# A change to a kernel

A Trainium2 kernel in Tile. Each change is traced through the code before it is run; then its result is given, and at the end why.

## The inputs

From the reference program:

~~~python
kernel_name = 'mk_decoder_postln_d2_seqx_r4_b2f78e'
~~~

The reference program's inputs, by name, type and shape:

~~~text
x: float32 [4, 1024, 256]
ctx_1024: float32 [4, 154, 256]
mask_BxS2_bk0: bool [4, 154]
L0_attn_w_in: float32 [768, 256]
L0_attn_b_in: float32 [768]
L0_attn_w_out: float32 [256, 256]
L0_attn_b_out: float32 [256]
L0_xattn_Wq: float32 [1024, 256]
L0_xattn_bq: float32 [1024]
L0_xattn_Wk: float32 [1024, 256]
L0_xattn_bk: float32 [1024]
L0_xattn_Wv: float32 [1024, 256]
L0_xattn_bv: float32 [1024]
L0_xattn_Wo: float32 [256, 1024]
L0_xattn_bo: float32 [256]
L0_ffn_w1: float32 [1024, 256]
L0_ffn_conv_w: float32 [1024, 1, 3]
L0_ffn_conv_b: float32 [1024]
L0_ffn_w2: float32 [256, 1024]
L1_attn_W_query: float32 [256, 256]
L1_attn_W_key: float32 [256, 256]
L1_attn_W_value: float32 [256, 256]
L1_xattn_Wq: float32 [256, 256]
L1_xattn_bq: float32 [256]
L1_xattn_Wkv: float32 [256, 512]
L1_xattn_bkv: float32 [512]
L1_xattn_Wo: float32 [256, 256]
L1_xattn_bo: float32 [256]
L1_ffn_W_r: float32 [256, 256]
L1_ffn_W_k: float32 [256, 256]
L1_ffn_W_v: float32 [256, 256]
L1_ffn_mu_r: float32 [256]
L1_ffn_mu_k: float32 [256]
~~~

## The kernel

This version passes the check below. Parts that the changes do not touch are left out, as marked.

~~~python
from contextlib import ExitStack
import concourse.bass as bass
import concourse.tile as tile
from concourse import mybir
from concourse.masks import make_causal_mask, make_identity
from concourse._compat import with_exitstack
F32 = mybir.dt.float32
BF16 = mybir.dt.bfloat16
U8 = mybir.dt.uint8
AF = mybir.ActivationFunctionType
ALU = mybir.AluOpType
AX = mybir.AxisListType
PSUM = bass.MemoryType.PSUM
P = 128
NB = 4
S = 1024
E = 256
LK = 154
NC = S // P
# ... lines 20 to 22 left out
RND = 12582912.0
@with_exitstack
def decoder_kernel(ctx: ExitStack, tc: tile.TileContext, a: dict, out: bass.AP):
    nc = tc.nc
    ctx.enter_context(nc.allow_non_contiguous_dma(reason="small strided parameter loads"))
    const = ctx.enter_context(tc.tile_pool(name="const", bufs=1))
    xpool = ctx.enter_context(tc.tile_pool(name="x", bufs=1))
    small = ctx.enter_context(tc.tile_pool(name="small", bufs=6))
# ... lines 31 to 35 left out
    def load(src, shape, tag, dtype=F32, pool=None):
        t = (pool or wpool).tile(shape, dtype, tag=tag, name=tag)
        nc.sync.dma_start(out=t, in_=src)
        return t
# ... lines 40 to 46 left out
        return load(src.partition_broadcast(P), [P, src.shape[0]], tag, pool=pool)
    xs = []
# ... lines 49 to 54 left out
        xs.append(xpool.tile([P, NC, E], F32, tag=f"x{b}", name=f"x{b}"))
# ... lines 56 to 72 left out
    ident = const.tile([P, P], F32, tag="ident", name="ident")
    make_identity(nc, ident)
    ident_bf = const.tile([P, P], BF16, tag="ident_bf", name="ident_bf")
# ... lines 76 to 89 left out
    def layernorm(b, dst=None, c0=0, n=NC, scalar=False):
        xb = xs[b][:, c0 : c0 + n, :]
# ... lines 92 to 113 left out
    def self_attention(wk, pss, psa):
        def pe(ins):
            tc.keep_in_program_order(ins)
        def mm(o, l, r, start, stop):
            pe(nc.tensor.matmul(o, l, r, start=start, stop=stop))
        def bank():
            return pss.tile([P, 512], F32, tag="s", name="s")
# ... lines 121 to 139 left out
        vts, nmps, nmts = [], [], []
# ... lines 141 to 155 left out
        events = []
        def at(when, f, *args):
            events.append((when, len(events), f, args))
        xTs, ons, sts, qss, pts, accs, ots = {}, {}, {}, {}, {}, {}, {}
        def x_transposed(b, e, q):
            if (e, q) == (0, 0):
                xTs[b] = wk.tile([P, 2, S], F32, tag="xT", name="xT", bufs=1)
            t = bank()
            for j in range(4):
                pe(nc.tensor.transpose(
                    t[:, j * P : (j + 1) * P], xs[b][:, 4 * q + j, e * P : (e + 1) * P], ident
                ))
            (nc.vector.tensor_copy, nc.scalar.copy)[e](xTs[b][:, e, q * 512 : (q + 1) * 512], t)
# ... lines 169 to 278 left out
        def b_unit(s, i, pair):
# ... lines 280 to 282 left out
            rows = [slice(64 * pair + 32 * g, 64 * pair + 32 * g + 32) for g in range(2)]
# ... lines 284 to 315 left out
        def weighted(s, i):
            b, t4 = divmod(s, 4)
            qh, pieces = b_sets[i]
            first, last = i in (0, 3), i in (2, 9)
# ... lines 320 to 333 left out
            if last:
                if qh == 0:
                    ots[s] = wk.tile([P, S], F32, tag="ot", name="ot")
                nc.scalar.copy(ots[s][:, qh * 512 : (qh + 1) * 512], acc)
        def normalised(s, i):
            b, t4 = divmod(s, 4)
            if t4 == 0 and i == 0:
                ons[b] = wk.tile([P, NC, E], F32, tag="on", name="on", bufs=1)
            ot = ots[s]
            c0 = 4 * i
            on = ons[b][:, :, t4 * 64 : (t4 + 1) * 64].rearrange("p c (g d) -> p c g d", g=4)
# ... lines 345 to 349 left out
            rs = small.tile([P, 4, 4], F32, tag="rs8", name="rs8", bufs=2)
# ... lines 351 to 357 left out
        def turned_back(b, e, q):
            if (e, q) == (0, 0):
                ots[b, "n"] = wk.tile([P, 2, S], F32, tag="onT", name="onT", bufs=1)
            t = bank()
            for j in range(4):
                pe(nc.tensor.transpose(
                    t[:, j * P : (j + 1) * P], ons[b][:, 4 * q + j, e * P : (e + 1) * P], ident
                ))
            nc.scalar.copy(ots[b, "n"][:, e, q * 512 : (q + 1) * 512], t)
        def out_projected(b, i):
            onT = ots[b, "n"]
            t = bank()
            for j in range(2):
                c = 2 * i + j
                for e in range(2):
                    mm(
                        t[:, j * E : (j + 1) * E],
                        onT[:, e, c * P : (c + 1) * P],
                        l0a_wo[:, e, :],
# ... lines 377 to 383 stand in the diff
            xb = xs[b][:, 2 * i : 2 * i + 2, :]
            nc.vector.scalar_tensor_tensor(xb, y, 0.0, xb, ALU.max, ALU.add)
            nc.vector.scalar_tensor_tensor(xb, y, 0.0, xb, ALU.min, ALU.add)
            if i % 2:
                layernorm(b, None, 2 * i - 2, 4)
        T = 20
        for b in range(NB):
            t0 = 4 * b * T
            for i in range(4):
                q, e = divmod(i, 2)
                if b:
                    at(t0 - 2 * T + (3.5, 7.5, 9.5, 11.5)[i], x_transposed, b, e, q)
                else:
                    at(-60 + i + q, x_transposed, b, e, q)
                at(t0 + (i // 2 - 1) * T + (3.5, 7.5)[i % 2], values, b, i)
                at(t0 + 5 * T + 3.5 + 4 * i, turned_back, b, e, q)
                at(t0 + (i // 2 + 7) * T + (11.5, 15.5)[i % 2] if b < 3 else t0 + 6 * T + i, out_projected, b, i)
        for i in range(2 * NB):
# ... lines 402 to 422 left out
        for s in range(4 * NB + 1):
# ... lines 424 to 430 left out
            if s > 0:
                at(s * T + 19, together, *[(b_unit, s - 1, 9, pair) for pair in range(2)])
        for _, _, f, args in sorted(events, key=lambda e: e[:2]):
            f(*args)
    with (
        tc.tile_pool(name="l0a", bufs=2, reuse_waits="tile") as wk,
        tc.tile_pool(name="ps_l0a", bufs=7, space=PSUM, reuse_waits="tile") as pss,
        tc.tile_pool(name="ps_l0o", bufs=1, space=PSUM, reuse_waits="tile") as psa,
    ):
        self_attention(wk, pss, psa)
    first_weights.close()
    more_weights = ExitStack()
    xwpool = more_weights.enter_context(tc.tile_pool(name="xw2", bufs=1, reuse_waits="tile"))
    l0x_wo = load_kxn("L0_xattn_wo", "xw3", xwpool)
    quantised = {}
    for name, c in (("L0_ffn_w1", 2), ("L0_ffn_w2", 8)):
        quantised[name] = (
# ... lines 448 to 485 stand in the diff
            nc.vector.tensor_reduce(asum, w, AX.X, ALU.add, apply_absolute_value=True)
            t = bank()
            pe(nc.tensor.matmul(t[:, 0:1], ones, asum, start=True, stop=True))
            wq, mean = quantised[name]
            nc.vector.tensor_scalar(mean, t[:, 0:1], 1.0 / (P * 2048), 1e-5, ALU.mult, ALU.max)
            sc = small.tile([P, 1], F32, tag="wsc", name="wsc")
            nc.vector.reciprocal(sc, mean)
            nc.vector.tensor_scalar(w, w, sc, RND, ALU.mult, ALU.add)
            nc.vector.tensor_scalar(w, w, RND, 1.0, ALU.subtract, ALU.min)
# ... lines 495 to 501 stand in the diff
                    t[:, j * P : (j + 1) * P], xs[b][:, 4 * q + j, e * P : (e + 1) * P], ident
                ))
            (nc.vector.tensor_copy, nc.scalar.copy)[e](xTs[b][:, e, q * 512 : (q + 1) * 512], t)
# ... lines 505 to 512 stand in the diff
                o = t[:, j // 2, (j % 2) * 256 : (j % 2) * 256 + LK]
# ... lines 514 to 531 stand in the diff
            for e in range(2):
                for g in range(4):
                    mm(
                        t[KR * g : KR * g + LR, :256].rearrange("p (t d) -> p t d", d=64),
                        ctxT[:, b, e, P:], wv[:, e, g], e == 0, e == 1,
                    )
# ... lines 538 to 544 stand in the diff
            b, qh, t4 = s // 8, s // 4 % 2, s % 4
            if i == 0:
                qts[s] = wk.tile([P, 2, 512], F32, tag="qt", name="qt")
            t = bank()
            t8 = 2 * t4 + i
            for e in range(2):
                mm(t, l0x_wq[:, e, t8 * P : (t8 + 1) * P], xTs[b][:, e, qh * 512 : qh * 512 + 512], e == 0, e == 1)
            nc.vector.tensor_scalar(qts[s][:, i, :], t, l0x_bq[:, t8 : t8 + 1], 0.125, ALU.add, ALU.mult)
        def scores(s, j):
            b, t4 = s // 8, s % 4
            t = slot().rearrange("p g (i n) -> p g i n", i=2)[:, :, :, :LK]
# ... lines 556 to 562 stand in the diff
            nc.vector.tensor_reduce(nmx.rearrange("p i g -> p g i"), t, AX.X, ALU.max, negate=True)
            u = wk.tile([P, 4, LK], F32, tag="u", name="u", bufs=3)
            for i in range(2):
                for g in range(2):
                    nc.scalar.activation(
                        u[:, 2 * i + g, :], t[:, g, i, :], AF.Exp,
                        bias=nmx[:, i, g : g + 1], accum_out=ssum[:, i, g : g + 1],
                    )
            nc.vector.reciprocal(rs, ssum)
            p = ps[(4 * s + j) % 5]
            rs = rs.rearrange("p i g -> p (i g)")
            for h in range(4):
                nc.gpsimd.tensor_scalar(
                    p[:, h * P : (h + 1) * P], u[:, h, :P], rs[:, h : h + 1], 1.0, ALU.mult, ALU.mult
                )
            nc.gpsimd.tensor_tensor(
                p[:, 4 * P :].rearrange("p (h n) -> p h n", h=4)[:, :, :LR],
                u[:, :, P:],
                rs.unsqueeze(2).to_broadcast([P, 4, LR]),
                ALU.mult,
            )
        def turned(s, j):
            if j == 0:
                pts[s] = wk.tile([P, 4, 512], F32, tag="pt", name="pt")
                prs[s] = wk.tile([P, 512], F32, tag="pr", name="pr")
            p = ps[(4 * s + j) % 5]
            t = bank()
            for h in range(4):
                pe(nc.tensor.transpose(t[:, h * P : (h + 1) * P], p[:, h * P : (h + 1) * P], ident))
            nc.vector.tensor_copy(pts[s][:, :, j * P : (j + 1) * P], t.rearrange("p (h n) -> p h n", h=4))
            t = bank()
            pe(nc.tensor.transpose(t[:, :P], p[:, 4 * P :], ident))
            nc.scalar.copy(prs[s][:, j * P : (j + 1) * P], t[:, :P])
        def weighted(s, i):
            b, t4 = s // 8, s % 4
# ... lines 598 to 607 stand in the diff
            c = 4 * qh + k
            for t8 in range(8):
                ot = ots[8 * b + 4 * qh + t8 // 2, t8 % 2]
                mm(t[:, :E], ot[:, k * P : (k + 1) * P], l0x_wo[:, t8, :], t8 == 0, t8 == 7)
# ... lines 612 to 656 stand in the diff
    l1x_w = load_kxn("L1_xattn_wqkv", "qkv")
    l1x_bq = load(a["L1_xattn_bq"], [P, 2], "bq")
    l1x_bk = load(a["L1_xattn_bk"], [P, 4], "bk")
    l1x_bv = load(a["L1_xattn_bv"], [P, 2], "bv")
    l1x_wo = load_kxn("L1_xattn_wo", "wo")
    l1x_bo = load_bcast("L1_xattn_bo", "bo")
    wr = load_kxn("L1_ffn_W_r", "fw1")
# ... lines 664 to 909 stand in the diff
        def mm(o, l, r, start, stop):
            pe(nc.tensor.matmul(o, l, r, start=start, stop=stop))
        def bank():
            return pss.tile([P, 512], F32, tag="s", name="s")
        LR = LK - P
        KR = 32
        bq4 = wk.tile([P, 2], F32, tag="bq4", name="bq4", bufs=1)
        nc.vector.tensor_scalar(bq4, l1x_bq, 0.25, None, ALU.mult)
# ... lines 918 to 921 left out
        nc.vector.tensor_reduce(
            row16, ident.rearrange("p (g r) -> p g r", g=4)[:, :, 16], AX.X, ALU.add
# ... lines 924 to 930 left out
        vts, vrs, krs, nmts = [], [], [], []
        for i in range(2):
# ... lines 933 to 936 left out
            vr = wk.tile([P, 4, P], F32, tag=f"vr{i}", name=f"vr{i}", bufs=1)
# ... lines 938 to 952 left out
        events = []
        def at(when, f, *args):
            events.append((when, len(events), f, args))
        xTs, bos, mfs, ons, kts, sts, qss, pts, ots = {}, {}, {}, {}, {}, {}, {}, {}, {}
# ... lines 957 to 969 left out
        def x_transposed(b, e, q):
            if (e, q) == (0, 0):
                xTs[b] = wk.tile([P, 2, S], F32, tag="xT", name="xT", bufs=1)
            t = bank()
            for j in range(4):
                pe(nc.tensor.transpose(
                    t[:, j * P : (j + 1) * P], xs[b][:, 4 * q + j, e * P : (e + 1) * P], ident
                ))
            (nc.vector.tensor_copy, nc.scalar.copy)[e](xTs[b][:, e, q * 512 : (q + 1) * 512], t)
        def keys(b, i):
            if i == 0:
                kts[b] = wk.tile([P, 4, LK], F32, tag="kt", name="kt")
            kt = kts[b]
            t = bank()
            for j in range(2):
                t4 = 2 * i + j
# ... lines 986 to 997 left out
            for g in range(4):
                rows = slice(32 * g, 32 * g + 32)
                nc.gpsimd.tensor_copy(krs[b % 2][rows, tiles, KR * g : KR * g + LR], kt[rows, tiles, P:])
        def values(b):
            t = bank()
            wv = l1x_w[:, :, 768 : 768 + E]
            for e in range(2):
                mm(t[:, :E], ctxT[:, b, e, :P], wv[:, e, :], e == 0, e == 1)
            nc.scalar.copy(vts[b % 2][:, :, 0:16], t[:, :E].rearrange("p (h d) -> p h d", h=H))
# ... lines 1007 to 1024 left out
        def queries(i, q):
            b, h = divmod(i, 2)
            if q == 0:
                sts[i] = wk.tile([P, S], F32, tag="sq", name="sq", bufs=1)
            t = bank()
            cols = slice(q * 512, (q + 1) * 512)
            for e in range(2):
                mm(t, l1x_w[:, e, h * P : (h + 1) * P], xTs[b][:, e, cols], e == 0, e == 1)
            nc.scalar.activation(sts[i][:, cols], t, AF.Identity, bias=bq4[:, h : h + 1], scale=0.25)
# ... lines 1034 to 1079 left out
            p = pts[s, qh, 4] = wk.tile([P, 512], F32, tag="pr", name="pr", bufs=3)
            nc.scalar.activation(p, t, AF.Exp)
        def weighted(s, qh):
            b, t4 = divmod(s, 4)
            acc = psa.tile([P, 512], F32, tag="o", name="acc")
            for g in range(4):
                mm(
                    acc[32 * g : 32 * g + 32, :], vts[b % 2][:, 4 * t4 + g, :], pts.pop((s, qh, g)),
                    True, False,
                )
            mm(acc, vrs[b % 2][:, t4, :], pts.pop((s, qh, 4)), False, True)
            if qh == 0:
                ots[s] = wk.tile([P, S], F32, tag="ot", name="ot")
            nc.scalar.copy(ots[s][:, qh * 512 : (qh + 1) * 512], acc)
# ... lines 1094 to 1096 left out
                ons[b] = wk.tile([P, NC, E], F32, tag="on", name="on", bufs=1)
# ... lines 1098 to 1112 left out
        def turned(b, e, q):
            if (e, q) == (0, 0):
                ots[b, "n"] = wk.tile([P, 2, S], F32, tag="xT", name="onT", bufs=1)
            t = bank()
            for j in range(4):
                pe(nc.tensor.transpose(
                    t[:, j * P : (j + 1) * P], ons[b][:, 4 * q + j, e * P : (e + 1) * P], ident
                ))
            nc.scalar.copy(ots[b, "n"][:, e, q * 512 : (q + 1) * 512], t)
# ... lines 1122 to 1187 left out
        T = 20
# ... lines 1189 to 1228 left out
        for _, _, f, args in sorted(events, key=lambda e: e[:2]):
            f(*args)
    with (
        tc.tile_pool(name="l1x", bufs=2, reuse_waits="tile") as wk,
        tc.tile_pool(name="ps_l1x", bufs=7, space=PSUM, reuse_waits="tile") as pss,
        tc.tile_pool(name="ps_l1y", bufs=1, space=PSUM, reuse_waits="tile") as psa,
# ... lines 1235 to 1249 left out
    w, bias = i["L0_attn_w_in"].T, i["L0_attn_b_in"]
    o["L0_attn_wqkv"] = w
    for n, key in enumerate(("bq", "bk")):
# ... lines 1253 to 1256 left out
    for key in ("q", "k", "v", "o"):
# ... lines 1258 to 1263 left out
    for key in ("query", "key"):
# ... lines 1265 to 1274 left out
    for key in ("W_r", "W_k", "W_v"):
# ... lines 1276 to 1278 left out
    for key in (
        "L0_attn_bq", "L0_attn_bk", "L0_attn_bv", "L0_xattn_bq", "L0_xattn_bk", "L0_xattn_bv", "L1_xattn_bq", "L1_xattn_bk", "L1_xattn_bv",
    ):
# ... lines 1282 to 1287 left out
    arrays, args = {}, {}
    for name, v in _laid_out(inputs).items():
        arrays[f"in_{name}_dram"] = v
        args[name] = nc.dram_tensor(
            f"in_{name}_dram", v.shape, mybir.dt.from_np(v.dtype), kind="ExternalInput"
        ).ap()
# ... lines 1294 to 1298 left out
~~~

## The check

Each version is built for the chip and then run in the instruction-level simulator with its race detector on. The run must end, and the outputs must be finite and agree with the reference within bounds. A version can fail by a data race, a semaphore race, a deadlock, NaN or inf, wrong values, a read of memory that it has not written, or a refusal by the build. The simulator fills memory that was never written with NaN and refuses most reads of bytes that still belong to an earlier tile. Tile gives a tile its slot at its first write; tiles of one tag take their slots in the order in which the code first writes them, while other ready work may be reordered; a deadlock over slots is found when the kernel is built. The race detector takes semaphore waits and drains, with what follows from them, as order. Queue order serves between TensorE's matmuls and transposes, except in the row-tile case below; on another engine it does not order a compute instruction's write after an earlier compute instruction's read, whatever the distance. It also counts as data races, when nothing orders them, two engines on one PSUM bank and 32-partition quadrant, reads included; two matmuls from different row tiles of one tiling mode into one bank and quadrant; and two Pool instructions in which different Q7 cores both read or both write the same 16 partitions, the cores being counted from each operand's start partition. A wait on an engine's compute instruction covers its earlier compute instructions. Most reads of SBUF or PSUM bytes last written under another tensor's name are refused, padding included.

## Change 1, to the kernel above

~~~diff
--- before.py
+++ after.py
@@ -377,7 +377,7 @@
                         e == 0,
                         e == 1,
                     )
-            y = wk.tile([P, 2, E], F32, tag="y0", name="y0", bufs=1)
+            y = wk.tile([P, 2, 512], F32, tag="p", name="y0", bufs=6)[:, :, :E]
             nc.vector.tensor_tensor(
                 y, t.rearrange("p (c n) -> p c n", c=2), bo2.unsqueeze(1).to_broadcast([P, 2, E]), ALU.add
             )
@@ -448,38 +448,43 @@
             fpool.tile([P, c, 2048 // c], BF16, tag=name, name=name),
             fpool.tile([P, 1], F32, tag=name + "_mean", name=name + "_mean"),
         )
-    def wide_cross_attention(wk, pss, pst):
-        def pe(ins):
-            tc.keep_in_program_order(ins)
-        def mm(o, l, r, start, stop):
-            pe(nc.tensor.matmul(o, l, r, start=start, stop=stop))
+    def pe(ins):
+        tc.keep_in_program_order(ins)
+    def mm(o, l, r, start, stop):
+        pe(nc.tensor.matmul(o, l, r, start=start, stop=stop))
+    events = []
+    def at(when, f, *args):
+        events.append((when, len(events), f, args))
+    def run_events():
+        for _, _, f, args in sorted(events, key=lambda e: e[:2]):
+            f(*args)
+        events.clear()
+    def banks_of(pss, pst):
         def slot():
             return pss.tile([P, 2, 512], F32, tag="s", name="s")
-        def bank():
-            return pst.tile([P, 512], F32, tag="t", name="t")
+        def bank(dtype=F32):
+            n = 512 if dtype == F32 else 1024
+            return pst.tile([P, n], dtype, tag="t", name="t")
+        return slot, bank
+    def wide_cross_attention(wk, wf, slot, bank):
         LR = LK - P
         KR = 32
-        ps, vrs = [], []
+        ps = []
         for i in range(5):
             p = wk.tile([P, 4 * P + 4 * KR], F32, tag=f"p{i}", name=f"p{i}", bufs=1)
             nc.gpsimd.memset(p, 0.0)
             ps.append(p)
-        for i in range(2):
-            vr = wk.tile([P, 4, P], F32, tag=f"vr{i}", name=f"vr{i}", bufs=1)
-            nc.gpsimd.memset(vr, 0.0)
-            vrs.append(vr)
+        vr = wk.tile([P, 4, P], F32, tag="vr", name="vr", bufs=1)
+        nc.gpsimd.memset(vr, 0.0)
         bo2 = wk.tile([P, E], F32, tag="bo2", name="bo2", bufs=1)
         def output_bias():
             t = bank()
             for p8 in range(8):
                 mm(t[:, :E], l0x_bv[:, p8 : p8 + 1].to_broadcast([P, P]), l0x_wo[:, p8, :], p8 == 0, p8 == 7)
             nc.vector.tensor_tensor(bo2, t[:, :E], l0x_bo, ALU.add)
-        events = []
-        def at(when, f, *args):
-            events.append((when, len(events), f, args))
         xTs, kts, vts, qts, pts, prs, ots, rss = {}, {}, {}, {}, {}, {}, {}, {}
         def weight_quant(name):
-            w = wk.tile([P, 2048], F32, tag="wf", name="wf", bufs=1)
+            w = wf.tile([P, 8, E], F32, tag="gt", name="wf", bufs=1).rearrange("p c n -> p (c n)")
             src = a[name].rearrange("(c p) n -> p c n", p=P)
             nc.sync.dma_start(out=w.rearrange("p (c n) -> p c n", c=src.shape[1]), in_=src)
             asum = small.tile([P, 1], F32, tag="asum", name="asum")
@@ -495,7 +500,7 @@
             nc.gpsimd.tensor_scalar(wq.rearrange("p c n -> p (c n)"), w, -1.0, 0.0, ALU.max, ALU.add)
         def x_transposed(b, e, q):
             if (e, q) == (0, 0):
-                xTs[b] = wk.tile([P, 2, S], F32, tag="xT", name="xT")
+                xTs[b] = wk.tile([P, 2, S], F32, tag="xT", name="xT", bufs=1)
             t = bank()
             for j in range(4):
                 pe(nc.tensor.transpose(
@@ -505,8 +510,7 @@
         def biased(b, c):
             nc.gpsimd.tensor_tensor(xs[b][:, c, :], xs[b][:, c, :], bo2, ALU.add)
         def keys(b, i):
-            if i == 0:
-                kts[b] = wk.tile([P, 8, LK], F32, tag="kt", name="kt")
+            kt = kts[b, i] = wk.tile([P, 4, LK], F32, tag=f"kt{i}", name=f"kt{i}", bufs=1)
             t = slot()
             for j in range(4):
                 t8 = 4 * i + j
@@ -514,18 +518,17 @@
                 for e in range(2):
                     mm(o, l0x_wk[:, e, t8 * P : (t8 + 1) * P], ctxT[:, b, e, :], e == 0, e == 1)
             nc.vector.tensor_tensor(
-                kts[b][:, 4 * i : 4 * i + 4, :],
+                kt,
                 t.rearrange("p a (c n) -> p (a c) n", c=2)[:, :, :LK],
                 l0x_bk[:, 4 * i : 4 * i + 4].unsqueeze(2).to_broadcast([P, 4, LK]),
                 ALU.add,
             )
         def values(b, n):
-            if n == 0:
-                vts[b] = wk.tile([P, 16, 64], F32, tag="v", name="v")
+            vts[b, n] = wk.tile([P, 8, 64], F32, tag=f"v{n}", name=f"v{n}", bufs=1)
             t = bank()
             for e in range(2):
                 mm(t, ctxT[:, b, e, :P], l0x_wv[:, e, n * 512 : (n + 1) * 512], e == 0, e == 1)
-            nc.scalar.copy(vts[b][:, 8 * n : 8 * n + 8, :].rearrange("p h d -> p (h d)"), t)
+            nc.scalar.copy(vts[b, n].rearrange("p h d -> p (h d)"), t)
         def last_values(b):
             t = bank()
             wv = l0x_wv.rearrange("p e (t g d) -> p e g t d", g=4, d=64)
@@ -538,7 +541,7 @@
             for g in range(4):
                 rows = slice(KR * g, KR * g + LR)
                 (nc.vector.tensor_copy, nc.scalar.copy)[g % 2](
-                    vrs[b % 2][rows, :, 64 * (g % 2) : 64 * (g % 2) + 64],
+                    vr[rows, :, 64 * (g % 2) : 64 * (g % 2) + 64],
                     t[rows, :256].rearrange("p (t d) -> p t d", d=64),
                 )
         def queries(s, i):
@@ -556,7 +559,7 @@
             for i in range(2):
                 for g in range(2):
                     rows = slice(64 * g, 64 * g + 64)
-                    mm(t[:, g, i, :], qts[s][rows, i, j * P : (j + 1) * P], kts[b][rows, 2 * t4 + i, :], True, True)
+                    mm(t[:, g, i, :], qts[s][rows, i, j * P : (j + 1) * P], kts[b, t4 // 2][rows, 2 * (t4 % 2) + i, :], True, True)
             nmx = small.tile([P, 2, 2], F32, tag="nmx", name="nmx")
             ssum = small.tile([P, 2, 2], F32, tag="ssum", name="ssum")
             rs = small.tile([P, 2, 2], F32, tag="rs", name="rs")
@@ -598,10 +601,10 @@
             pt, pr = pts[s], prs[s]
             o = bank()
             for g in range(2):
-                mm(o[64 * g : 64 * g + 64, :], vts[b][:, 4 * t4 + 2 * i + g, :], pt[:, 2 * i + g, :], True, False)
+                mm(o[64 * g : 64 * g + 64, :], vts[b, t4 // 2][:, 4 * (t4 % 2) + 2 * i + g, :], pt[:, 2 * i + g, :], True, False)
             rows = slice(64 * i, 64 * i + 64)
-            mm(o, vrs[b % 2][rows, t4, :], pr[rows, :], False, True)
-            ots[s, i] = wk.tile([P, 512], F32, tag="ot", name="ot", bufs=15)
+            mm(o, vr[rows, t4, :], pr[rows, :], False, True)
+            ots[s, i] = wk.tile([P, 512], F32, tag="ot", name="ot", bufs=13)
             nc.scalar.copy(ots[s, i], o)
         def out_projected(b, qh, k):
             t = bank()
@@ -612,45 +615,303 @@
             nc.vector.tensor_tensor(xs[b][:, c, :], t[:, :E], xs[b][:, c, :], ALU.add)
             if k == 3:
                 layernorm(b, None, 4 * qh, 4)
-        at(5.7, output_bias)
-        at(36.5, weight_quant, "L0_ffn_w1")
-        at(68.5, weight_quant, "L0_ffn_w2")
+        at(6.7, output_bias)
+        at(20.5, weight_quant, "L0_ffn_w1")
+        at(36.5, weight_quant, "L0_ffn_w2")
         for b in range(NB):
             t0 = 32 * b
             for i in range(4):
-                at(t0 - 9.5 + i, x_transposed, b, i % 2, i // 2)
+                at(t0 - (4.9, 4.5, 2.5, 1.5)[i], x_transposed, b, i % 2, i // 2)
             for c in range(NC):
-                at(t0 + 6 + c, biased, b, c)
+                at(t0 + 7 + c, biased, b, c)
             for i in range(2):
-                at(t0 - 5.7 + 2 * i, keys, b, i)
-                at(t0 + 0.5 + i, values, b, i)
-            at(t0 + 2.5, last_values, b)
+                at(t0 + (1.5 if i else -5.7), keys, b, i)
+                at(t0 + (7.5 if i else 0.5), values, b, i)
+            at(t0 + 7.55, last_values, b)
         for s in range(8 * NB):
             for j in range(4):
                 at(4 * s + j, scores, s, j)
-                at(4 * s + j + 2.4, turned, s, j)
+                at(4 * s + j + 3.4, turned, s, j)
             for i in range(2):
                 at(4 * s - 3.4 + 2 * i, queries, s, i)
-                at(4 * s + 7.6 + 2 * i, weighted, s, i)
+                at(4 * s + 8.6 + 2 * i, weighted, s, i)
             if s % 4 == 3:
                 for k in range(4):
                     last = s == 8 * NB - 1
-                    at(4 * s + (9.7 + k if last else (14.45, 18.45, 22.45, 24.45)[k]), out_projected, s // 8, s // 4 % 2, k)
-        for _, _, f, args in sorted(events, key=lambda e: e[:2]):
-            f(*args)
-    with (
-        tc.tile_pool(name="l0x", bufs=2, reuse_waits="tile") as wk,
-        tc.tile_pool(name="ps_l0x", bufs=2, space=PSUM, reuse_waits="tile") as pss,
-        tc.tile_pool(name="ps_l0t", bufs=4, space=PSUM, reuse_waits="tile") as pst,
-    ):
-        wide_cross_attention(wk, pss, pst)
+                    at(4 * s + (10.7 + k if last else 14.45 + 2 * k), out_projected, s // 8, s // 4 % 2, k)
+    def feed_forward(wf, bank):
+        w1q, w1m = quantised["L0_ffn_w1"]
+        w2q, w2m = quantised["L0_ffn_w2"]
+        cw = load(a["L0_ffn_conv_w"], [P, 8, 3], "cw", pool=wf)
+        cb = load(a["L0_ffn_conv_b"], [P, 8], "cb", pool=wf)
+        scs, dqs, xqTs, rows, edges, gts, ams, sc2s, dq2s, gqs, sts = ({} for _ in range(11))
+        Q = 4
+        N = S // Q
+        def act_scales(amax, wmean):
+            n = amax.shape[1]
+            am = small.tile([P, n], F32, tag=f"am{n}", name="am", bufs=2)
+            nc.vector.tensor_scalar(am, amax, 1e-5, None, ALU.max)
+            sc = small.tile([P, n], F32, tag=f"sc{n}", name="sc", bufs=2)
+            nc.vector.reciprocal(sc, am)
+            nc.vector.tensor_scalar(sc, sc, 127.0, None, ALU.mult)
+            dq = small.tile([P, n], F32, tag=f"dq{n}", name="dq", bufs=2)
+            nc.vector.tensor_scalar(dq, am, wmean, 1.0 / 127.0, ALU.mult, ALU.mult)
+            return sc, dq
+        def token_scales(b):
+            amax = small.tile([P, NC], F32, tag="amax", name="amax", bufs=2)
+            nc.vector.tensor_reduce(amax, xs[b], AX.X, ALU.max, apply_absolute_value=True)
+            scs[b], dqs[b] = act_scales(amax, w1m)
+        def quantised_x(b, q):
+            if q == 0:
+                xqTs[b] = wf.tile([P, 2, S], BF16, tag="xqT", name="xqT", bufs=1)
+            t = bank(BF16)
+            xr = wf.tile([P, 4, E], F32, tag="xr", name="xr", bufs=1)
+            nc.vector.tensor_tensor(
+                xr, xs[b][:, 4 * q : 4 * q + 4, :],
+                scs[b][:, 4 * q : 4 * q + 4].unsqueeze(2).to_broadcast([P, 4, E]), ALU.mult,
+            )
+            xq = wf.tile([P, 4, E], BF16, tag="xq", name="xq", bufs=1)
+            nc.vector.tensor_scalar(xq, xr, RND, RND, ALU.add, ALU.subtract)
+            for e in range(2):
+                for j in range(4):
+                    o = t[:, e * 512 + j * P : e * 512 + (j + 1) * P]
+                    pe(nc.tensor.transpose(o, xq[:, j, e * P : (e + 1) * P], ident_bf))
+            nc.scalar.copy(xqTs[b][:, :, q * 512 : (q + 1) * 512], t.rearrange("p (e n) -> p e n", e=2))
+        def token_rows(b, q):
+            if q == 0:
+                rows[b] = wf.tile([P, S], F32, tag="dqr", name="dqr", bufs=1)
+            t = bank()
+            for j in range(4):
+                c = 4 * q + j
+                pe(nc.tensor.transpose(
+                    t[:, j * P : (j + 1) * P], dqs[b][:, c : c + 1].to_broadcast([P, P]), ident
+                ))
+            nc.scalar.copy(rows[b][:, q * 512 : (q + 1) * 512], t)
+        def edge_tokens(b):
+            t = bank()
+            beside = lambda r: r[:, N - 1 : N - 1 + 3 * N].rearrange("p (q n) -> p q n", n=N)[:, :, 0:2]
+            for hc in range(8):
+                o = t[:, 8 * hc : 8 * hc + 6].rearrange("p (q n) -> p q n", n=2)
+                for e in range(2):
+                    mm(o, w1q[:, e, hc * P : (hc + 1) * P], beside(xqTs[b][:, e, :]), e == 0, e == 1)
+            ed = edges[b] = wf.tile([P, 8, 3, 2], F32, tag="ed", name="ed", bufs=1)
+            dq = small.tile([P, 3, 2], F32, tag="dqe", name="dqe", bufs=2)
+            nc.vector.tensor_copy(dq, beside(rows[b]))
+            nc.vector.tensor_tensor(
+                ed.rearrange("p c q n -> p c (q n)"),
+                t[:, :64].rearrange("p (c n) -> p c n", c=8)[:, :, :6],
+                dq.rearrange("p q n -> p (q n)").unsqueeze(1).to_broadcast([P, 8, 6]), ALU.mult,
+            )
+            for n in range(2):
+                nc.vector.tensor_tensor(
+                    ed[:, :, :, n], ed[:, :, :, n],
+                    cw[:, :, 2 * n : 2 * n + 1].to_broadcast([P, 8, 3]), ALU.mult,
+                )
+        def hidden(b, r, m):
+            if m == 0:
+                gts[b, r] = wf.tile([P, 8, N], F32, tag="gt", name="gt", bufs=1)
+            g2 = gts[b, r]
+            t = bank()
+            for i in range(2):
+                hc = 2 * m + i
+                for e in range(2):
+                    mm(
+                        t[:, i * N : (i + 1) * N], w1q[:, e, hc * P : (hc + 1) * P],
+                        xqTs[b][:, e, r * N : (r + 1) * N], e == 0, e == 1,
+                    )
+            ht = wf.tile([P, 2, N], F32, tag="ht", name="ht", bufs=2)
+            nc.vector.tensor_tensor(
+                ht, t.rearrange("p (i n) -> p i n", i=2),
+                rows[b][:, r * N : (r + 1) * N].unsqueeze(1).to_broadcast([P, 2, N]), ALU.mult,
+            )
+            for i in range(2):
+                hc = 2 * m + i
+                g = g2[:, hc, :]
+                nc.scalar.activation(
+                    g, ht[:, i, :], AF.Identity, bias=cb[:, hc : hc + 1], scale=cw[:, hc, 1:2]
+                )
+                nc.vector.scalar_tensor_tensor(
+                    g[:, 1:], ht[:, i, : N - 1], cw[:, hc, 0:1], g[:, 1:], ALU.mult, ALU.add
+                )
+                nc.vector.scalar_tensor_tensor(
+                    g[:, : N - 1], ht[:, i, 1:], cw[:, hc, 2:3], g[:, : N - 1], ALU.mult, ALU.add
+                )
+        def gated(b, r):
+            g = gts[b, r]
+            if r > 0:
+                nc.vector.tensor_tensor(g[:, :, 0], g[:, :, 0], edges[b][:, :, r - 1, 0], ALU.add)
+            if r < Q - 1:
+                nc.vector.tensor_tensor(g[:, :, N - 1], g[:, :, N - 1], edges[b][:, :, r, 1], ALU.add)
+            nc.scalar.activation(g, g, AF.Silu)
+            am = ams[b, r] = wf.tile([P, N], F32, tag="am", name="am", bufs=1)
+            nc.vector.tensor_reduce(
+                am, g.rearrange("p c n -> p n c"), AX.X, ALU.max, apply_absolute_value=True
+            )
+        def hidden_scales(b, r):
+            t = bank()
+            for j in range(2):
+                pe(nc.tensor.transpose(t[:, j * P : (j + 1) * P], ams[b, r][:, j * P : (j + 1) * P], ident))
+            amax = small.tile([P, 2], F32, tag="amax2", name="amax2", bufs=2)
+            nc.vector.tensor_reduce(amax, t[:, :N].rearrange("p (j n) -> p j n", j=2), AX.X, ALU.max)
+            sc2s[b, r], dq2s[b, r] = act_scales(amax, w2m)
+        def quantised_hidden(b, r):
+            t = bank()
+            for j in range(2):
+                pe(nc.tensor.transpose(
+                    t[:, j * P : (j + 1) * P], sc2s[b, r][:, j : j + 1].to_broadcast([P, P]), ident
+                ))
+            g = gts[b, r]
+            nc.vector.tensor_tensor(g, g, t[:, :N].unsqueeze(1).to_broadcast([P, 8, N]), ALU.mult)
+            gqs[b, r] = wf.tile([P, 8, N], BF16, tag="gq", name="gq", bufs=1)
+            nc.vector.tensor_scalar(gqs[b, r], g, RND, RND, ALU.add, ALU.subtract)
+        def fed_forward(b, r):
+            t = bank()
+            for i in range(2):
+                for hc in range(8):
+                    mm(
+                        t[:, i * E : (i + 1) * E], gqs[b, r][:, hc, i * P : (i + 1) * P], w2q[:, hc, :],
+                        hc == 0, hc == 7,
+                    )
+            for i in range(2):
+                xb = xs[b][:, 2 * r + i, :]
+                nc.vector.scalar_tensor_tensor(
+                    xb, t[:, i * E : (i + 1) * E], dq2s[b, r][:, i : i + 1], xb, ALU.mult, ALU.add
+                )
+            layernorm(b, None, 2 * r, 2)
+        def schedule(b, t0, length):
+            def on(share, f, *args):
+                at(t0 + length * share / 100.0, f, b, *args)
+            on(0, token_scales)
+            for q in range(2):
+                on(3 + 2 * q, quantised_x, q)
+                on(5.5 + 2 * q, token_rows, q)
+            on(9, edge_tokens)
+            for r in range(Q):
+                u = 11 + 21 * r
+                for m in range(4):
+                    on(u + 2 * m, hidden, r, m)
+                on(u + 8, gated, r)
+                on(u + 14, hidden_scales, r)
+                on(u + 16.5, quantised_hidden, r)
+                on(u + 22, fed_forward, r)
+        return schedule
+    def wide_self_attention(wk, slot, bank, T, start):
+        am_w = wk.tile([P, 2, E], F32, tag="aw", name="aw", bufs=1)
+        def joined_weight():
+            t = slot()
+            for m in range(2):
+                for e in range(2):
+                    mm(t[:, m, :E], l1a_wqT[:, e, m * P : (m + 1) * P], l1a_wkT[:, e, :], e == 0, e == 1)
+            nc.vector.tensor_scalar(am_w, t[:, :, :E], 0.0625, None, ALU.mult)
+        xTs, qts, vts, pts, ptTs = {}, {}, {}, {}, {}
+        def x_transposed(b, e):
+            if e == 0:
+                xTs[b] = wk.tile([P, 2, S], F32, tag="xT", name="xT", bufs=2)
+            t = slot()
+            for c in range(NC):
+                pe(nc.tensor.transpose(
+                    t[:, c // 4, (c % 4) * P : (c % 4 + 1) * P], xs[b][:, c, e * P : (e + 1) * P], ident
+                ))
+            nc.scalar.copy(xTs[b][:, e, :], t.rearrange("p a n -> p (a n)"))
+        def queries(b, m):
+            if m == 0:
+                qts[b] = wk.tile([P, 2, S], F32, tag="qt", name="qt")
+            t = slot()
+            for q in range(2):
+                for e in range(2):
+                    mm(
+                        t[:, q, :], am_w[:, e, m * P : (m + 1) * P], xTs[b][:, e, q * 512 : (q + 1) * 512],
+                        e == 0, e == 1,
+                    )
+            nc.scalar.copy(qts[b][:, m, :], t.rearrange("p a n -> p (a n)"))
+        def values(b, i):
+            if i == 0:
+                vts[b] = wk.tile([P, NC, E], F32, tag="v", name="v")
+            t = slot()
+            for j in range(4):
+                c = 4 * i + j
+                for e in range(2):
+                    mm(
+                        t[:, j // 2, (j % 2) * E : (j % 2 + 1) * E], xTs[b][:, e, c * P : (c + 1) * P],
+                        l1a_wv[:, e, :], e == 0, e == 1,
+                    )
+            nc.scalar.copy(
+                vts[b][:, 4 * i : 4 * i + 4, :], t.rearrange("p a (c n) -> p (a c) n", c=2)
+            )
+        def scores(b, c):
+            t = slot()
+            for q in range(2):
+                for m in range(2):
+                    mm(
+                        t[:, q, :], xTs[b][:, m, c * P : (c + 1) * P], qts[b][:, m, q * 512 : (q + 1) * 512],
+                        m == 0, m == 1,
+                    )
+            s = t.rearrange("p a n -> p (a n)")
+            nmx = small.tile([P, 1], F32, tag="nmx1", name="nmx1")
+            ssum = small.tile([P, 1], F32, tag="ssum1", name="ssum1")
+            rs = small.tile([P, 1], F32, tag="rs1", name="rs1")
+            nc.vector.tensor_reduce(nmx, s, AX.X, ALU.max, negate=True)
+            p = wk.tile([P, S], F32, tag="p", name="p", bufs=3)
+            nc.scalar.activation(p, s, AF.Exp, bias=nmx, accum_out=ssum)
+            nc.vector.reciprocal(rs, ssum)
+            pts[b, c] = p, rs
+        def turned(b, c):
+            p, _ = pts[b, c]
+            pt = ptTs[b, c] = wk.tile([P, NC, P], F32, tag="pt", name="pt", bufs=3)
+            for q in range(2):
+                t = bank()
+                for j in range(4):
+                    i = 4 * q + j
+                    pe(nc.tensor.transpose(t[:, j * P : (j + 1) * P], p[:, i * P : (i + 1) * P], ident))
+                (nc.vector.tensor_copy, nc.scalar.copy)[q](
+                    pt[:, 4 * q : 4 * q + 4, :], t.rearrange("p (j n) -> p j n", j=4)
+                )
+        def weighted(b, c):
+            _, rs = pts.pop((b, c))
+            pt = ptTs.pop((b, c))
+            y = bank()
+            for i in range(NC):
+                mm(y[:, :E], pt[:, i, :], vts[b][:, i, :], i == 0, i == NC - 1)
+            nc.vector.scalar_tensor_tensor(
+                xs[b][:, c, :], y[:, :E], rs, xs[b][:, c, :], ALU.mult, ALU.add
+            )
+            if c % 4 == 3:
+                layernorm(b, None, c - 3, 4, True)
+        at(start - 0.01, joined_weight)
+        for b in range(NB):
+            t0 = start + T * b
+            on = lambda share, f, *args: at(t0 + T * share / 100.0, f, *args)
+            for e in range(2):
+                on(1.5 * e if b == 0 else -26 + 7 * e, x_transposed, b, e)
+                on(3 + 4 * e if b == 0 else -12.5 + 9 * e, queries, b, e)
+                on(11 + 4 * e if b == 0 else 5.5 + 9 * e, values, b, e)
+            for c in range(NC):
+                on(6 + 11.5 * c, scores, b, c)
+                on(6 + 11.5 * c + 11, turned, b, c)
+                on(6 + 11.5 * c + 15, weighted, b, c)
+    ps_stack = ExitStack()
+    slot, bank = banks_of(
+        ps_stack.enter_context(tc.tile_pool(name="ps_ms", bufs=2, space=PSUM, reuse_waits="tile")),
+        ps_stack.enter_context(tc.tile_pool(name="ps_mt", bufs=4, space=PSUM, reuse_waits="tile")),
+    )
+    ff_stack = ExitStack()
+    wf = ff_stack.enter_context(tc.tile_pool(name="ffn", bufs=1, side="right", reuse_waits="tile"))
+    schedule = feed_forward(wf, bank)
+    with tc.tile_pool(name="l0x", bufs=2, reuse_waits="tile") as wk:
+        wide_cross_attention(wk, wf, slot, bank)
+        start, T = 139.0, 25.0
+        ends = (54.0, 92.0, 130.0, start + 1.1 * T, start + 2.7 * T)
+        for b in range(NB):
+            schedule(b, ends[b], ends[b + 1] - ends[b])
+        later = [e for e in events if e[0] >= start]
+        events[:] = [e for e in events if e[0] < start]
+        run_events()
+        events[:] = later
     more_weights.close()
     second_weights.close()
     wpool = ctx.enter_context(tc.tile_pool(name="w2", bufs=1, reuse_waits="tile"))
     mid_weights = ExitStack()
     mpool = mid_weights.enter_context(tc.tile_pool(name="w3", bufs=1, reuse_waits="tile"))
-    cw = load(a["L0_ffn_conv_w"], [P, 8, 3], "cw", pool=mpool)
-    cb = load(a["L0_ffn_conv_b"], [P, 8], "cb", pool=mpool)
     l1a_wqT = load_kxn("L1_attn_W_query", "aw1", mpool)
     l1a_wkT = load_kxn("L1_attn_W_key", "aw2", mpool)
     l1a_wv = load_kxn("L1_attn_W_value", "aw3", mpool)
@@ -664,246 +925,12 @@
     wkk = load_kxn("L1_ffn_W_k", "fw2")
     wv = load_kxn("L1_ffn_W_v", "fw3")
     mus = load(a["L1_ffn_mu"], [P, 2, 2], "mus")
-    def feed_forward_and_attention(wk, pss, pst, psf):
-        def pe(ins):
-            tc.keep_in_program_order(ins)
-        def mm(o, l, r, start, stop):
-            pe(nc.tensor.matmul(o, l, r, start=start, stop=stop))
-        def slot():
-            return pss.tile([P, 2, 512], F32, tag="s", name="s")
-        def bank():
-            return pst.tile([P, 512], F32, tag="t", name="t")
-        def fbank(dtype=F32):
-            return psf.tile([P, 512], dtype, tag="f", name="f")
-        w1q, w1m = quantised["L0_ffn_w1"]
-        w2q, w2m = quantised["L0_ffn_w2"]
-        hts = []
-        for i in range(2):
-            ht = wk.tile([P, S + 2], F32, tag=f"ht{i}", name=f"ht{i}", bufs=1)
-            nc.gpsimd.memset(ht[:, 0:1], 0.0)
-            nc.gpsimd.memset(ht[:, S + 1 : S + 2], 0.0)
-            hts.append(ht)
-        events = []
-        def at(when, f, *args):
-            events.append((when, len(events), f, args))
-        scs, dqs, sc2s, dq2s, xqTs, rows, gts, ams, gqs = {}, {}, {}, {}, {}, {}, {}, {}, {}
-        def act_scales(amax, wmean):
-            am = small.tile([P, NC], F32, tag="am", name="am", bufs=2)
-            nc.vector.tensor_scalar(am, amax, 1e-5, None, ALU.max)
-            sc = small.tile([P, NC], F32, tag="sc", name="sc", bufs=4)
-            nc.vector.reciprocal(sc, am)
-            nc.vector.tensor_scalar(sc, sc, 127.0, None, ALU.mult)
-            dq = small.tile([P, NC], F32, tag="dq", name="dq", bufs=4)
-            nc.vector.tensor_scalar(dq, am, wmean, 1.0 / 127.0, ALU.mult, ALU.mult)
-            return sc, dq
-        def token_scales(b):
-            amax = small.tile([P, NC], F32, tag="amax", name="amax", bufs=2)
-            nc.vector.tensor_reduce(amax, xs[b], AX.X, ALU.max, apply_absolute_value=True)
-            scs[b], dqs[b] = act_scales(amax, w1m)
-        def quantised_x(b, q):
-            if q == 0:
-                xqTs[b] = wk.tile([P, 2, S], BF16, tag="xqT", name="xqT", bufs=1)
-            ts = [fbank(BF16) for _ in range(2)]
-            xr = wk.tile([P, 4, E], F32, tag="xr", name="xr", bufs=1)
-            nc.vector.tensor_tensor(
-                xr, xs[b][:, 4 * q : 4 * q + 4, :],
-                scs[b][:, 4 * q : 4 * q + 4].unsqueeze(2).to_broadcast([P, 4, E]), ALU.mult,
-            )
-            xq = wk.tile([P, 4, E], BF16, tag="xq", name="xq", bufs=1)
-            nc.vector.tensor_scalar(xq, xr, RND, RND, ALU.add, ALU.subtract)
-            for j in range(4):
-                for e in range(2):
-                    pe(nc.tensor.transpose(ts[e][:, j * P : (j + 1) * P], xq[:, j, e * P : (e + 1) * P], ident_bf))
-            for e in range(2):
-                nc.scalar.copy(xqTs[b][:, e, q * 512 : (q + 1) * 512], ts[e])
-        def token_rows(b, kind, tag, q):
-            if q == 0:
-                rows[b, tag] = wk.tile([P, S], F32, tag=tag, name=tag, bufs=1)
-            t = fbank()
-            vals = kind[b]
-            for j in range(4):
-                c = 4 * q + j
-                pe(nc.tensor.transpose(
-                    t[:, j * P : (j + 1) * P], vals[:, c : c + 1].to_broadcast([P, P]), ident
-                ))
-            nc.scalar.copy(rows[b, tag][:, q * 512 : (q + 1) * 512], t)
-        def hidden(b, hc):
-            if hc == 0:
-                gts[b] = wk.tile([P, 8, S], F32, tag="gt", name="gt", bufs=1)
-                ams[b] = wk.tile([P, S], F32, tag="am1", name="am1", bufs=1)
-            ht = hts[hc % 2]
-            for q in range(2):
-                t = fbank()
-                cols = slice(q * 512, (q + 1) * 512)
-                for e in range(2):
-                    mm(t, w1q[:, e, hc * P : (hc + 1) * P], xqTs[b][:, e, cols], e == 0, e == 1)
-                nc.vector.tensor_tensor(
-                    ht[:, 1 + q * 512 : 1 + (q + 1) * 512], t, rows[b, "dq"][:, cols], ALU.mult
-                )
-            g = gts[b][:, hc, :]
-            nc.scalar.activation(
-                g, ht[:, 1 : S + 1], AF.Identity, bias=cb[:, hc : hc + 1], scale=cw[:, hc, 1:2]
-            )
-            nc.vector.scalar_tensor_tensor(g, ht[:, 0:S], cw[:, hc, 0:1], g, ALU.mult, ALU.add)
-            nc.vector.scalar_tensor_tensor(g, ht[:, 2 : S + 2], cw[:, hc, 2:3], g, ALU.mult, ALU.add)
-        def gated(b, i):
-            g = gts[b][:, 4 * i : 4 * i + 4, :].rearrange("p c s -> p (c s)")
-            nc.scalar.activation(g, g, AF.Silu)
-            for hc in range(4 * i, 4 * i + 4):
-                ab = ams[b] if hc == 0 else wk.tile([P, S], F32, tag="ab", name="ab")
-                nc.scalar.activation(ab, gts[b][:, hc, :], AF.Abs)
-                if hc > 0:
-                    nc.vector.tensor_tensor(ams[b], ams[b], ab, ALU.max)
-        def hidden_scales(b, q):
-            if q == 0:
-                scs[b, "a"] = small.tile([P, NC], F32, tag="amax2", name="amax2", bufs=2)
-            t = fbank()
-            for j in range(4):
-                c = 4 * q + j
-                pe(nc.tensor.transpose(t[:, j * P : (j + 1) * P], ams[b][:, c * P : (c + 1) * P], ident))
-            nc.vector.tensor_reduce(
-                scs[b, "a"][:, 4 * q : 4 * q + 4], t.rearrange("p (j n) -> p j n", j=4), AX.X, ALU.max
-            )
-            if q == 1:
-                sc2s[b], dq2s[b] = act_scales(scs[b, "a"], w2m)
-        def quantised_hidden(b, hc):
-            if hc == 0:
-                gqs[b] = wk.tile([P, 8, S], BF16, tag="gq", name="gq", bufs=1)
-            g = gts[b][:, hc, :]
-            nc.vector.tensor_tensor(g, g, rows[b, "sc"], ALU.mult)
-            nc.vector.tensor_scalar(gqs[b][:, hc, :], g, RND, RND, ALU.add, ALU.subtract)
-        def fed_forward(b, k):
-            t = fbank()
-            for i in range(2):
-                c = 2 * k + i
-                for hc in range(8):
-                    mm(
-                        t[:, i * E : (i + 1) * E], gqs[b][:, hc, c * P : (c + 1) * P], w2q[:, hc, :],
-                        hc == 0, hc == 7,
-                    )
-            for i in range(2):
-                c = 2 * k + i
-                xb = xs[b][:, c, :]
-                nc.vector.scalar_tensor_tensor(
-                    xb, t[:, i * E : (i + 1) * E], dq2s[b][:, c : c + 1], xb, ALU.mult, ALU.add
-                )
-            if k % 2:
-                layernorm(b, None, 2 * k - 2, 4, True)
-        am_w = wk.tile([P, 2, E], F32, tag="aw", name="aw", bufs=1)
-        def joined_weight():
-            t = slot()
-            for m in range(2):
-                for e in range(2):
-                    mm(t[:, m, :E], l1a_wqT[:, e, m * P : (m + 1) * P], l1a_wkT[:, e, :], e == 0, e == 1)
-            nc.vector.tensor_scalar(am_w, t[:, :, :E], 0.0625, None, ALU.mult)
-        xTs, qts, vts, pts, ptTs = {}, {}, {}, {}, {}
-        def x_transposed(b, e):
-            if e == 0:
-                xTs[b] = wk.tile([P, 2, S], F32, tag="xT", name="xT", bufs=1)
-            t = slot()
-            for c in range(NC):
-                pe(nc.tensor.transpose(
-                    t[:, c // 4, (c % 4) * P : (c % 4 + 1) * P], xs[b][:, c, e * P : (e + 1) * P], ident
-                ))
-            nc.scalar.copy(xTs[b][:, e, :], t.rearrange("p a n -> p (a n)"))
-        def queries(b, m):
-            if m == 0:
-                qts[b] = wk.tile([P, 2, S], F32, tag="qt", name="qt", bufs=1)
-            t = slot()
-            for q in range(2):
-                for e in range(2):
-                    mm(
-                        t[:, q, :], am_w[:, e, m * P : (m + 1) * P], xTs[b][:, e, q * 512 : (q + 1) * 512],
-                        e == 0, e == 1,
-                    )
-            nc.scalar.copy(qts[b][:, m, :], t.rearrange("p a n -> p (a n)"))
-        def values(b, i):
-            if i == 0:
-                vts[b] = wk.tile([P, NC, E], F32, tag="v", name="v", bufs=1)
-            t = slot()
-            for j in range(4):
-                c = 4 * i + j
-                for e in range(2):
-                    mm(
-                        t[:, j // 2, (j % 2) * E : (j % 2 + 1) * E], xTs[b][:, e, c * P : (c + 1) * P],
-                        l1a_wv[:, e, :], e == 0, e == 1,
-                    )
-            nc.scalar.copy(
-                vts[b][:, 4 * i : 4 * i + 4, :], t.rearrange("p a (c n) -> p (a c) n", c=2)
-            )
-        def scores(b, c):
-            t = slot()
-            for q in range(2):
-                for m in range(2):
-                    mm(
-                        t[:, q, :], xTs[b][:, m, c * P : (c + 1) * P], qts[b][:, m, q * 512 : (q + 1) * 512],
-                        m == 0, m == 1,
-                    )
-            s = t.rearrange("p a n -> p (a n)")
-            nmx = small.tile([P, 1], F32, tag="nmx1", name="nmx1")
-            ssum = small.tile([P, 1], F32, tag="ssum1", name="ssum1")
-            rs = small.tile([P, 1], F32, tag="rs1", name="rs1")
-            nc.vector.tensor_reduce(nmx, s, AX.X, ALU.max, negate=True)
-            p = wk.tile([P, S], F32, tag="p", name="p", bufs=3)
-            nc.scalar.activation(p, s, AF.Exp, bias=nmx, accum_out=ssum)
-            nc.vector.reciprocal(rs, ssum)
-            pts[b, c] = p, rs
-        def turned(b, c):
-            p, _ = pts[b, c]
-            pt = ptTs[b, c] = wk.tile([P, NC, P], F32, tag="pt", name="pt")
-            for q in range(2):
-                t = bank()
-                for j in range(4):
-                    i = 4 * q + j
-                    pe(nc.tensor.transpose(t[:, j * P : (j + 1) * P], p[:, i * P : (i + 1) * P], ident))
-                nc.scalar.copy(pt[:, 4 * q : 4 * q + 4, :], t.rearrange("p (j n) -> p j n", j=4))
-        def weighted(b, c):
-            _, rs = pts.pop((b, c))
-            pt = ptTs.pop((b, c))
-            y = bank()
-            for i in range(NC):
-                mm(y[:, :E], pt[:, i, :], vts[b][:, i, :], i == 0, i == NC - 1)
-            nc.vector.scalar_tensor_tensor(
-                xs[b][:, c, :], y[:, :E], rs, xs[b][:, c, :], ALU.mult, ALU.add
-            )
-            if c % 4 == 3:
-                layernorm(b, None, c - 3, 4, True)
-        T = 100
-        at(T - 5, joined_weight)
-        for b in range(NB):
-            t0 = b * T
-            early = 30 if b else 0
-            at(t0 - early, token_scales, b)
-            for q in range(2):
-                at(t0 + 2 + 2 * q - early, quantised_x, b, q)
-                at(t0 + 5.5 + q - early, token_rows, b, dqs, "dq", q)
-                at(t0 + 28 + 21 * q, gated, b, q)
-                at(t0 + 56 + q, hidden_scales, b, q)
-                at(t0 + 59 + q, token_rows, b, sc2s, "sc", q)
-            for hc in range(8):
-                at(t0 + 8 + 4.5 * hc, hidden, b, hc)
-                at(t0 + 60.5 + 0.1 * hc, quantised_hidden, b, hc)
-            for k in range(4):
-                at(t0 + 82 + 2 * k, fed_forward, b, k)
-            t0 += T
-            for e in range(2):
-                at(t0 + 1.5 * e, x_transposed, b, e)
-                at(t0 + 3 + 4 * e, queries, b, e)
-                at(t0 + 11 + 4 * e, values, b, e)
-            for c in range(NC):
-                at(t0 + 19 + 9 * c, scores, b, c)
-                at(t0 + 19 + 9 * c + 11, turned, b, c)
-                at(t0 + 19 + 9 * c + 14, weighted, b, c)
-        for _, _, f, args in sorted(events, key=lambda e: e[:2]):
-            f(*args)
-    with (
-        tc.tile_pool(name="mid", bufs=2, reuse_waits="tile") as wk,
-        tc.tile_pool(name="ps_ms", bufs=2, space=PSUM, reuse_waits="tile") as pss,
-        tc.tile_pool(name="ps_mt", bufs=2, space=PSUM, reuse_waits="tile") as pst,
-        tc.tile_pool(name="ps_mf", bufs=2, space=PSUM, reuse_waits="tile") as psf,
-    ):
-        feed_forward_and_attention(wk, pss, pst, psf)
+    with tc.tile_pool(name="mid", bufs=2, reuse_waits="tile") as wk:
+        wide_self_attention(wk, slot, bank, T, start)
+        run_events()
     mid_weights.close()
+    ff_stack.close()
+    ps_stack.close()
     def cross_attention_and_feed_forward(wk, pss, psa):
         def pe(ins):
             tc.keep_in_program_order(ins)
~~~

### Trace

1. Hunks in order.
 - `y` in `out_projected` becomes `[P, 2, 512]`, tag "p", bufs=6, sliced to E.
 - `pe`, `mm`, `at`, `run_events` and `banks_of` move outward. Tag "t" can hold a BF16 `[P, 1024]` tile.
 - In the wide cross attention, `vr` is single, `xT` bufs=1, keys split into `kt0`/`kt1` and values into `v0`/`v1` (bufs=1), `ot` bufs=13, and `wf` takes tag "gt" of the ffn pool. Event times shift.
 - `feed_forward` is rewritten by quarters of 256 tokens in pool "ffn" on the right side.
 - `wide_self_attention` gets `xT`, `qt`, `v` bufs=2, `pt` bufs=3, and new times.
 - PSUM pools `ps_ms` (2x2 banks) and `ps_mt` (4) span both phases. Events are split at 139.

2. `y`: the slice gives `[P, 2, E]`, so `tensor_tensor` keeps its shapes, and the later reads use that view. The other tiles of tag "p" stand in lines left out. Its write and reads sit inside one call, so it holds a slot only briefly.

3. PSUM: 2·2 + 4 = 8 banks, exactly the total, and the three l0a PSUM pools close before. BF16 `[P, 1024]` is 2048 bytes, one bank. `quantised_x` writes at `e * 512 + j * P`, up to 1024, all written before the ScalarE copy. The BF16 transpose keeps its input dtype, and the PSUM page allows a ScalarE read at any dtype. Legal.

4. Single buffers in the cross attention, with t0 = 32b.
 - `xT`: the last reader of batch b-1 is `queries(8b-1, 1)` at 32b-5.4; the new tile comes at 32b-4.9. Writes run at -4.9, -4.5, -2.5, -1.5; `queries(8b, 0)` at -3.4 needs only q=0, present. The qh=1 queries begin at 12.6.
 - `kt0` is rewritten at -5.7; its last reader is `scores(8b-3, 3)` at -9. `kt1` is rewritten at 1.5 after the read at -1, and first read by s=8b+2 at 8.
 - `v0` at 0.5 follows the last read at -1.4. `v1` at 7.5 and `vr` at 7.55 follow `weighted(8b-1, 1)` at 6.6; first reads come at 8.6 or later.
 All clear.

5. `ot`, 13 slots: group g allocates at 16g+8.6+2n, n=0..7, and is last read at 16g+32.45 (k=3). By then the next group has allocated at 24.6, 26.6, 28.6, 30.6: 12 live. No slot cycle. For the last group, `weighted(31, 1)` is at 134.6 and projection k=0 at 134.7. The p ring of 5 has `turned` 3.4 later and reuse 5 later. `pt`: s+2 allocates at 4s+11.4, after the read at 4s+10.6. Clear.

6. Tag "gt", bufs=1: weight quantisation at 20.5 and 36.5, first `hidden` at 54 + 0.11·38 = 58.2. `wf` has 8·256 = 2048 elements, matching the old shape. Batch 0's last projection is at 48.45, before `token_scales` at 54; batch 1 80.45 before 92; batch 2 112.45 before 130; batch 3 137.7 before 166.5.

7. Feed-forward arithmetic. `beside` slices 255..1022 into three rows of 256, taking tokens (255,256), (511,512), (767,768): inside S. Is each edge paired with the right tap? n=0 uses cw 0 and is added to column 0 of quarter r from edge r-1; n=1 uses cw 2 and is added to column 255 from edge r. Correct. The 6 of 8 PSUM columns read per hc are the ones written. Groups in one bank finish one after another, each starting afresh; the first_mm clear removes bits only, so finished sums stay.

8. Quarter lifetimes: `hidden(r+1, 0)` at u+21 takes "gt", last read by `quantised_hidden(r)` at u+16.5. `gq` is read at u+22 and rewritten at u+37.5. `am` goes u+8 to u+14; `dq2` (two slots) u+14 to u+22. `ed` and `xqT` finish before the next batch. The multiply by `t` takes one PSUM input only. `layernorm(…, 2)` has a body left out.

9. Event split: everything that touches the l0x pool's tiles lies below 139. The later feed-forward events use `wf`, `small` and `bank`, still open. Left-side pools close in stack order; ffn is on the right. Cross-attention space: removed about 31 KiB, added about 31.5 KiB; the total cannot be formed from the printed lines.

10. Self attention against feed-forward: batch 1 transposes at 164-6.5 = 157.5 and its last feed is at 92 + 0.96·38 = 128.5. Batch 2: 182.5 against 165.0. Batch 3: 207.5 against 204.9. In order.

11. Order inside self attention for b > 0: transposes at -26 and -19, queries at -12.5 and -3.5, scores from 6, values at 5.5 and 14.5, `weighted` from 21. Producers come first.

12. For b = 0 the shares differ: transposes at 0 and 1.5, and `on(3 + 4 * e if b == 0 else -12.5 + 9 * e, queries, b, e)` gives queries at 3 and 7. Does scores wait for both? `on(6 + 11.5 * c, scores, b, c)` holds for every b, so `scores(0, 0)` is at 6. In absolute times: `queries(0, 0)` 139.75, `scores(0, 0)` 140.5, `queries(0, 1)` 140.75. `run_events` sorts by time, so the code emits `scores(0, 0)` before `queries(0, 1)`.

13. What is read? `scores` runs m in 0, 1 with `qts[b][:, m, q * 512 : (q + 1) * 512]`. `queries(0, 0)` writes only `qts[b][:, 0, :]` of the `[P, 2, S]` tile. The half `qts[0][:, 1, :]`, 4 KiB per partition, has no writer before this matmul. Tile derives dependencies from the traced accesses, so the later write by `queries(0, 1)` becomes a write after a read, not a producer. TensorE is also held in program order by `pe`, so the scores matmul goes before the one that would feed the write. The old first scores share, 19, came after query share 7, so the hazard is new.

14. Is there anything else that could fill those bytes? `qt` has bufs=2 and this is the first tile of its tag in the newly opened pool "mid"; its bytes are untouched or belong to a closed pool's tiles. Either way the read takes bytes not written under this tile. The later `scores(0, 1)` at 17.5 reads a full tile.

15. Weighing: the earlier phases close on the printed lines, apart from the unseen tiles of tag "p", `layernorm` and space. The read in step 13 is certain on every schedule, since trace order fixes it. NaN or wrong scores would only follow from it. Forecast: the version fails by reading an unwritten half of `qts[0]` in `scores(0, 0)`.

Verdict before the run: it reads memory that it has not written, or goes out of bounds (chance of passing: 3 in 100).

### Result

The version read memory that it had not written, or went out of bounds.

~~~text
RuntimeError: Attempt to read data for sbuf tensor qt_14124 (id: 1430) accessed memory that's potentially conflicting with
  - p4_7652 (line 474, id: 516)
  - vr_7654 (line 477, id: 517)
~~~

## Trying a fix

Steps 12 and 13 found it. `qt_14124` is `qts[0]`, whose second half lacks a writer before `scores(0, 0)`; `p4_7652` (line 474) and `vr_7654` (line 477) are tiles of the closed pool "l0x" over the same bytes. A repair must emit `queries(0, 1)` before that read.

~~~diff
--- before.py
+++ after.py
@@ -884,5 +884,5 @@
             for e in range(2):
                 on(1.5 * e if b == 0 else -26 + 7 * e, x_transposed, b, e)
-                on(3 + 4 * e if b == 0 else -12.5 + 9 * e, queries, b, e)
+                on(3 + 2 * e if b == 0 else -12.5 + 9 * e, queries, b, e)
                 on(11 + 4 * e if b == 0 else 5.5 + 9 * e, values, b, e)
             for c in range(NC):
~~~

`queries(0, 1)` moves from 140.75 to 140.25, after both transposes (139 and 139.375) and before `scores(0, 0)` at 140.5, so both halves of `qts[0]` are written first. No tile or slot is added. For later batches queries and values already precede their readers. The remaining risk is a fault that the stopped run hid: a data race, or wrong values through the unseen `layernorm` with two chunks. That weighs little. Chance of passing: 86 in 100.

The patched version passed the check.

The run confirms that tracing `queries(0, 1)` before `scores(0, 0)` removes the refused read, and that the check finds no second fault behind it; the patched version was not run on a chip. The patch cures the fault, since the producer now comes first. It gives up only the early place of `scores(0, 0)` between the two queries. Moving the first scores later than 140.75 is another place to mend.

## Why change 1 failed

The deciding rule is the check's refusal of bytes last written under another tensor's name; Tile cannot order a read after a write that the code emits later. The original kernel has the same two functions, save for `bufs=1` on `qt`, but there the first scores came at share 19, after queries at 3 and 7. By the code, a chip would multiply leftover bytes into the first scores (not run).

The trace in hindsight. The forecast was right; steps 12 and 13 decided it.

Step 3 is false in "the three l0a PSUM pools close before": there are two, `ps_l0a` with 7 banks and `ps_l0o` with 1; `l0a` itself is SBUF.

Step 14 left open whether the bytes were untouched or a closed pool's; the message settles it for the closed pool. Step 2 rested on unseen tiles of tag "p", step 8 on the left-out body of `layernorm`, and step 9 on a space total that cannot be formed. The build reached simulation, so space was not refused, and the patched version passed with all three as they stood.

To carry over. When event times are rescheduled, check each producer's offset, special first-trip ones included, against its consumer's new offset, and count every slice of the tile that the consumer reads.
